# A change to a kernel

A Trainium2 kernel in raw Bass. Each change is traced through the code before it is run; then its result is given, and at the end why.

## The inputs

The reference program's inputs, by name, type and shape:

~~~text
x: float32 [1024, 128]
src: int32 [32768]
dst: int32 [32768]
edge_attr_64: float32 [32768, 64]
L0_gnn_mW1: float32 [320, 256]
L0_gnn_mb1: float32 [256]
L0_gnn_mW2: float32 [256, 256]
L0_gnn_mb2: float32 [256]
L0_gnn_mW3: float32 [256, 128]
L0_gnn_mb3: float32 [128]
L0_gnn_uW1: float32 [384, 256]
L0_gnn_ub1: float32 [256]
L0_gnn_uW2: float32 [256, 256]
L0_gnn_ub2: float32 [256]
L0_gnn_uW3: float32 [256, 128]
L0_gnn_ub3: float32 [128]
L1_gnn_W: float32 [128, 128]
L1_gnn_b: float32 [128]
~~~

## The kernel

This version passes the check below. Parts that the changes do not touch are left out, as marked.

~~~python
from contextlib import ExitStack
import concourse.bass as bass
from concourse import mybir
P = 128
ALU = mybir.AluOpType
ACT = mybir.ActivationFunctionType
F32 = mybir.dt.float32
F32R = mybir.dt.float32r
BF16 = mybir.dt.bfloat16
F16 = mybir.dt.float16
I32 = mybir.dt.int32
AX_X = mybir.AxisListType.X
LN_EPS = 1e-5
def gnn_preln_kernel(nc, x, src_cols, dst_cols, edge_attr_t, mW1, mb1, mW2, mb2_cols, mW3, mb3,
                     uW1, ub1_cols, uW2, ub2_cols, uW3, ub3, gcn_W, gcn_b, out):
    N, D = x.shape
    TILES = src_cols.shape[1]
    ED = edge_attr_t.shape[0]
    H = mW2.shape[0]
    NC = N // P
    KH = H // P
    GT = 4
    GE = GT * P
    GROUPS = TILES // GT
    HB = 512
    NH = N // HB
    HC = NC // NH
    halves_by_m = [(n, m) for n in range(NH) for m in range(KH)]
    RING = 4
    AT = 3
    PAIR_ATT = 32
    assert D == P and 2 * ED == P and H == 2 * P and GROUPS % 2 == 0
    table_a = nc.dram_tensor("table_a", [N, H], F32).ap()
    table_b = nc.dram_tensor("table_b", [N, H], F32).ap()
    with ExitStack() as ctx:
        def sb(name, shape, dt=F32):
            return ctx.enter_context(nc.sbuf_tensor(name, shape, dt))
        def sem(name):
            return ctx.enter_context(nc.semaphore(name))
        bank = [ctx.enter_context(nc.psum_tensor(f"bank{i}", [P, HB], F32)) for i in range(8)]
        acc_bank = bank[0:2]
        z1_bank = bank[2:4]
        z1t_bank = bank[4]
        z2_bank = bank[5:7]
        msg_bank = bank[7]
        tab_bank = [bank[2], bank[3], bank[0], bank[1]]
        u1_bank = [bank[2:4], bank[4:6]]
        u2_bank = [bank[6:8], bank[0:2]]
        u3_bank = bank[2:4]
        h2t_bank = bank[4:6]
        xw_bank = bank[6:8]
        agg_bank = bank[0:2]
        x_sb = sb("x_sb", [P, NC, D])
        ends_i = sb("ends_i", [P, 2, TILES], I32)
        src_i, dst_i = ends_i[:, 0, :], ends_i[:, 1, :]
        w1_sb = sb("w1_sb", [P, 2, H])
        w1e_sb = sb("w1e_sb", [P, H])
        b1_row = sb("b1_row", [1, H])
        w2_sb = sb("w2_sb", [P, KH, H])
# ... lines 60 to 62 left out
        u1_sb = sb("u1_sb", [P, 3, H])
        ub1_sb = sb("ub1_sb", [P, KH])
        u2_sb = sb("u2_sb", [P, KH, H])
        ub2_sb = sb("ub2_sb", [P, KH])
# ... lines 67 to 71 left out
        iota_h = sb("iota_h", [P, N], F16)
        ident = sb("ident", [P, P])
        ones_bf = sb("ones_bf", [P, P], BF16)
        zeros_bf = sb("zeros_bf", [P, HB], BF16)
        ones_row = sb("ones_row", [1, P])
        ones_col = sb("ones_col", [P, 1])
# ... lines 78 to 93 left out
        tab_sb = sb("tab_sb", [P, NC, 2, H])
        uh_sb = sb("uh_sb", [P, KH, N])
        xb_sb = sb("xb_sb", [P, NC, D])
        src_f = sb("src_f", [P, TILES])
# ... lines 98 to 111 left out
        oh_src_c = sb("oh_src_c", [P, GT, N], BF16)
        oh_dst_c = sb("oh_dst_c", [P, RING, GT, P], BF16)
        off_dst = sb("off_dst", [P, AT, P], F16)
        c_sb = sb("c_sb", [P, 2, N])
# ... lines 116 to 172 left out
        tab_ready = sem("tab_ready")
        tab_stored = sem("tab_stored")
        uh_psum = sem("uh_psum")
        uh_ready = sem("uh_ready")
# ... lines 177 to 181 left out
        c_hot_dve = sem("c_hot_dve")
        c_hot_act = sem("c_hot_act")
        off_made = sem("off_made")
        c_used = sem("c_used")
        c_psum = sem("c_psum")
        c_ready = sem("c_ready")
        ct_psum = sem("ct_psum")
        ct_ready = sem("ct_ready")
# ... lines 190 to 230 left out
        def exists(g):
            return not isinstance(g, int) or 0 <= g < GROUPS
        def wait(engine, semaphore, value):
            if not isinstance(value, int) or value > 0:
                engine.wait_ge(semaphore, value)
        UNUSED = GT * (RING - 1)
        def visits(engine, c):
            first_visit = engine.value_load(range_i[0:1, c, 0:1], min_val=0, max_val=NC * GROUPS)
            end_visit = engine.value_load(range_i[0:1, c, 1:2], min_val=1, max_val=NC * GROUPS)
            shift = engine.value_load(range_i[0:1, c, 2:3], min_val=-NC * GROUPS, max_val=GROUPS)
            def tile0_of(visit):
                return GT * nc.s_assert_within(
                    visit + shift, 0, GROUPS - 1,
                    skip_runtime_bounds_check_because="visits of a chunk run over its range of groups")
            return first_visit, end_visit, tile0_of
        FIRST = -3
        def run_groups(engine, group, start, after=None):
            for g in range(start, 2):
                group(g, g % 2, g // 2)
                if after and g in after:
                    after[g]()
            with engine.Fori(1, GROUPS // 2 - 2) as i:
                for b in range(2):
                    group(2 * i + b, b, i)
            for g in range(GROUPS - 4, GROUPS + 1):
                group(g, g % 2, g // 2)
        @block.sync
        def _(sp):
# ... lines 259 to 281 left out
            def load_edges(g, b):
                cols = edge_attr_t[:, bass.ds(g * GE, GE)]
                sp.dma_start(e_raw[0:ED, b, :], cols).then_inc(e_loaded[b], 16)
                sp.dma_start(e_raw[ED:P, b, :], cols).then_inc(e_loaded[b], 16)
            load_edges(0, 0)
            load_edges(1, 1)
            sp.wait_ge(tab_ready, NC)
            sp.dma_start(table_a.rearrange("(c p) n -> p c n", p=P), tab_sb[:, :, 0, :]).then_inc(tab_stored, 16)
            sp.dma_start(table_b.rearrange("(c p) n -> p c n", p=P), tab_sb[:, :, 1, :]).then_inc(tab_stored, 16)
# ... lines 291 to 294 left out
            for half in range(NH):
                sp.wait_ge(out_ready, half + 1)
                c0, c1 = half * NC // NH, (half + 1) * NC // NH
                sp.dma_start(out[c0 * P:c1 * P, :].rearrange("(c p) d -> p c d", p=P),
                             o_sb[:, c0:c1, :]).then_inc(stored, 16)
            sp.wait_ge(stored, 16 * NH)
        @block.gpsimd
        def _(pool):
            steps = [0]
            def step(ins):
                steps[0] += 1
                ins.then_inc(pool_step, 1)
                pool.wait_ge(pool_step, steps[0])
            nc.gpsimd.iota(iota_f[:, :], pattern=[[1, N]], base=0, channel_multiplier=0,
                           allow_small_or_imprecise_dtypes=True).then_inc(consts_pool, 1)
            nc.gpsimd.memset(ones_bf[:, :], 1.0).then_inc(consts_pool, 1)
            nc.gpsimd.memset(zeros_bf[:, :], 0.0).then_inc(consts_pool, 1)
            nc.gpsimd.memset(ones_row[:, :], 1.0).then_inc(consts_pool, 1)
            nc.gpsimd.memset(ones_col[:, :], 1.0).then_inc(consts_pool, 1)
            nc.gpsimd.iota(back_iota[:, :], pattern=[[-1, GROUPS]], base=GROUPS, channel_multiplier=0,
                           allow_small_or_imprecise_dtypes=True).then_inc(consts_pool, 1)
            step(nc.gpsimd.memset(ident[:, :], 0.0))
            nc.gpsimd.affine_select(out=ident[:, :], in_=ident[:, :], compare_op=ALU.not_equal, fill=1.0,
# ... lines 318 to 326 left out
            def gather_src(p, s, n):
                b, q = s // 2, s % 2
                wait(pool, z1_ready, p - 3)
                copied = p + 1
                if not isinstance(p, int):
# ... lines 332 to 341 left out
            def gather_dst(p, s, n):
                b, q = s // 2, s % 2
                landed = 16 * (n + 1)
                if not isinstance(p, int):
                    landed = pool.to_reg(landed)
                for t in range(2):
# ... lines 348 to 354 left out
            def gather_step(p, s, n):
                if not isinstance(p, int) or p + 1 < 2 * GROUPS:
                    gather_src(p + 1, (s + 1) % 4, n + (s + 1) // 4)
                gather_dst(p, s, n)
            gather_src(0, 0, 0)
            for s in range(4):
                gather_step(s, s, 0)
            with pool.Fori(1, GROUPS // 2 - 1) as i:
                for s in range(4):
                    gather_step(4 * i + s, s, i)
            for s in range(4):
                gather_step(2 * GROUPS - 4 + s, s, GROUPS // 2 - 1)
        @block.tensor
        def _(pe):
            pe.wait_ge(consts_pool, 7)
            for c in range(NC):
                if c % HC == 0:
                    pe.wait_ge(h_ready, c // HC + 1)
                mm = nc.tensor.transpose(bank[c // HC][:, (c % HC) * P:(c % HC + 1) * P], h_sb[:, c, :], ident[:, :])
                if c % HC == HC - 1:
                    mm.then_inc(ht_psum, 1)
            pe.wait_ge(chunks_marked, 1)
            marks = in_chunk.rearrange("p c (g t) -> p t (c g)", t=GT)
            for t in range(GT):
                mm = nc.tensor.matmul(bank[4][0:1, :], ones_bf[:, 0:1], marks[:, t, :], start=(t == 0),
                                      stop=(t == GT - 1))
            mm.then_inc(marks_psum, 1)
            pe.wait_ge(w_lo_ready, W1_SPLITS)
            for c in range(NC):
                if c == 0 or c == 3:
                    pe.wait_ge(h_lo_ready, 1 if c == 0 else 2)
                if c >= 4:
                    pe.wait_ge(tab_ready, c - 3)
                to = tab_bank[c % 4][:, :]
                part = slice(c * P, (c + 1) * P)
                nc.tensor.matmul(to, h_hi[:, part], w1_hi[:, :], start=True, stop=False, skip_group_check=True)
                nc.tensor.matmul(to, h_hi[:, part], w1_lo[:, :], start=False, stop=False, skip_group_check=True)
                nc.tensor.matmul(to, h_lo[:, part], w1_hi[:, :], start=False, stop=False, skip_group_check=True)
                nc.tensor.matmul(to[:, 0:H], one_r[:, :], b1_hi[:, :], start=False, stop=False, skip_group_check=True)
                nc.tensor.matmul(to[:, 0:H], one_r[:, :], b1_lo[:, :], start=False, stop=True,
                                 skip_group_check=True).then_inc(tab_psum, 1)
            pe.wait_ge(tab_ready, NC)
            pe.wait_ge(ranges_ready, 1)
            def turn_chunk(c):
                pe.wait_ge(c_ready, c + 1)
                wait(pe, ct_ready, c)
                for s in range(NC):
                    mm = nc.tensor.transpose(bank[6 + s // 4][:, (s % 4) * P:(s % 4 + 1) * P],
                                             c_sb[:, c % 2, s * P:(s + 1) * P], ident[:, :])
                mm.then_inc(ct_psum, 1)
            for c in range(NC):
                first_visit = pe.value_load(range_i[0:1, c, 0:1], min_val=0, max_val=NC * GROUPS)
                end_visit = pe.value_load(range_i[0:1, c, 1:2], min_val=1, max_val=NC * GROUPS)
                cb = bank[2 * (c % 2):2 * (c % 2) + 2]
                if c >= 2:
                    pe.wait_ge(c_ready, c - 1)
                for n in range(NH):
                    nc.tensor.matmul(cb[n][:, :], zeros_bf[:, 0:P], zeros_bf[:, :], start=True, stop=False,
                                     skip_group_check=True)
                with pe.Fori(first_visit, end_visit) as visit:
                    for j in range(GT):
                        if j == 0:
                            pe.wait_ge(c_hot_act, visit + 2)
                        pe.wait_ge(c_hot_dve, visit * GT + (j + 1))
                        for n in range(NH):
                            mm = nc.tensor.matmul(cb[n][:, :], oh_dst_c[:, visit % RING, j, :],
                                                  oh_src_c[:, j, n * HB:(n + 1) * HB],
                                                  start=False, stop=False, skip_group_check=True)
                        mm.then_inc(c_used, 1)
                for n in range(NH):
                    mm = nc.tensor.matmul(cb[n][:, :], zeros_bf[:, 0:P], zeros_bf[:, :], start=False, stop=True,
                                          skip_group_check=True)
                mm.then_inc(c_psum, 1)
                if c:
                    turn_chunk(c - 1)
            def update_of_node(k):
                m, n = k // NH, k % NH
                if k == 0:
                    pe.wait_ge(w_lo_ready, len(splits))
                    pe.wait_ge(c_ready, NC - 1)
                if k >= 2:
                    pe.wait_ge(uh_ready, k - 1)
                to = bank[k % 2][:, :]
                pairs = [x.rearrange("p (b a n) -> p b a n", a=2, n=PAIR_ATT)
                         for x in (to, h_hi[:, n * HB:(n + 1) * HB], h_lo[:, n * HB:(n + 1) * HB])]
                part = slice(m * P, (m + 1) * P)
                for j, (w, x) in enumerate(((u_node_hi, h_hi), (u_node_lo, h_hi), (u_node_hi, h_lo))):
                    nc.tensor.matmul(to, w[:, 0, part], x[:, n * HB:(n + 1) * HB], start=(j == 0), stop=False,
                                     skip_group_check=True)
                for w, x in ((u_node_hi, 1), (u_node_lo, 1), (u_node_hi, 2)):
                    for a in range(2):
                        mm = nc.tensor.matmul(pairs[0][:, :, a, :], w[:, 1, part], pairs[x][:, :, 1 - a, :],
                                              start=False, stop=(w is u_node_hi and x == 2), skip_group_check=True)
                mm.then_inc(uh_psum, 1)
            def first_layer(g, b, q):
                if q == 0:
                    pe.wait_ge(e_ready, g + 1)
                for t in range(2):
                    ee = e_hl[:, b, (2 * q + t) * P:(2 * q + t + 1) * P]
                    to = z1_bank[q][:, t * H:(t + 1) * H]
                    nc.tensor.matmul(to, ee, w1e_hi[:, :], start=(t == 0), stop=False, skip_group_check=True)
                    mm = nc.tensor.matmul(to, ee, w1e_lo[:, :], start=False, stop=True, skip_group_check=True)
                mm.then_inc(z1_psum, 1)
            def transpose_pair(g, q):
                wait(pe, z1_ready, 2 * g + q + 1)
                wait(pe, h1_lo_ready, 2 * g + q)
                for k in range(KH):
                    for t in range(2):
                        mm = nc.tensor.transpose(z1t_bank[:, (2 * k + t) * P:(2 * k + t + 1) * P],
                                                 z1_sb[:, q, t, k * P:(k + 1) * P], ident[:, :])
                mm.then_inc(z1t_psum, 1)
            def second_layer(g, b, m):
                if m == 0:
                    pe.wait_ge(h1_lo_ready, 2 * g + 2)
                wait(pe, h2_ready, 2 * g + m - 1)
                parts = [(w, a, k) for w, a in ((w2_hi, h1_hi), (w2_lo, h1_hi), (w2_hi, h1_lo)) for k in range(KH)]
                for n, (w, a, k) in enumerate(parts):
                    mm = nc.tensor.matmul(z2_bank[m][:, :], w[:, k, m * P:(m + 1) * P], a[:, b, k, :],
                                          start=(n == 0), stop=(n == len(parts) - 1))
                mm.then_inc(z2_psum, 1)
            def messages(g, tiles):
                if tiles[0] == 0:
                    pe.wait_ge(h2_ready, 2 * g + 2)
                    wait(pe, m_lo_ready, g)
                for t in tiles:
                    for k in range(KH):
                        mm = nc.tensor.matmul(msg_bank[:, t * D:(t + 1) * D], h2_sb[:, k, t * P:(t + 1) * P],
                                              w3_sb[:, k, :], start=(t == 0 and k == 0), stop=(k == KH - 1),
                                              skip_group_check=True)
                mm.then_inc(m_psum, 1)
            def scatter(g, b, t):
                if t == 0:
                    pe.wait_ge(m_lo_ready, g + 1)
                pe.wait_ge(inc_ready, GT * g + (t + 1))
                for part in (m_hi, m_lo):
                    for n in range(NH):
                        mm = nc.tensor.matmul(acc_bank[n][:, :], part[:, b, t, :], inc[:, t, n * HB:(n + 1) * HB],
                                              start=False, stop=False, skip_group_check=True)
                mm.then_inc(scattered, 1)
            def start_sums():
                pe.wait_ge(cb3_ready, 1)
                for c in range(NC):
                    nc.tensor.matmul(acc_bank[c // 4][:, (c % 4) * P:(c % 4 + 1) * P], cb3[:, c, :], ident[:, :],
                                     start=(c % 4 == 0), stop=False, skip_group_check=True)
            def group(g, b, i):
                now, nxt, ahead, past = exists(g), exists(g + 1), exists(g + 2), exists(g - 1)
                if now:
                    second_layer(g, b, 0)
                if nxt:
                    transpose_pair(g + 1, 0)
                if now:
                    second_layer(g, b, 1)
                if past:
                    scatter(g - 1, 1 - b, 0)
                if nxt:
                    transpose_pair(g + 1, 1)
                if past:
                    scatter(g - 1, 1 - b, 1)
                if now:
                    messages(g, (0, 1))
                if ahead:
                    first_layer(g + 2, b, 0)
                if now:
                    messages(g, (2, 3))
                if ahead:
                    first_layer(g + 2, b, 1)
                if past:
                    scatter(g - 1, 1 - b, 2)
                    scatter(g - 1, 1 - b, 3)
                if isinstance(g, int) and g == 0:
                    start_sums()
            def before_first_layer():
                update_of_node(0)
                update_of_node(1)
                pe.wait_ge(c_ready, NC)
            def before_second_layer():
                update_of_node(2)
                update_of_node(3)
                pe.wait_ge(ct_ready, NC)
                pe.wait_ge(uh_ready, KH * NH)
            run_groups(pe, group, FIRST, {-3: before_first_layer, -2: lambda: turn_chunk(NC - 1),
                                          -1: before_second_layer})
            for n, m in halves_by_m:
                if m == 0:
                    pe.wait_ge(sum_ready[n], 1)
                nc.tensor.matmul(u1_bank[n][m][:, :], u1_sb[:, 1, m * P:(m + 1) * P], sum_t[:, n * HB:(n + 1) * HB],
                                 start=True, stop=True).then_inc(u1_psum, 1)
            for n, m in halves_by_m:
                if m == 0:
                    pe.wait_ge(u1_ready, KH * (n + 1))
                for kk in range(KH):
                    mm = nc.tensor.matmul(u2_bank[n][m][:, :], u2_sb[:, kk, m * P:(m + 1) * P],
                                          uh_sb[:, kk, n * HB:(n + 1) * HB], start=(kk == 0), stop=(kk == KH - 1))
                mm.then_inc(u2_psum, 1)
            for c in range(NC):
                if c % HC == 0:
                    pe.wait_ge(u2_ready, KH * (c // HC + 1))
                for kk in range(KH):
                    mm = nc.tensor.matmul(u3_bank[c // HC][:, (c % HC) * D:(c % HC + 1) * D],
                                          u_a[:, kk, c * P:(c + 1) * P], u3_sb[:, kk, :],
                                          start=(kk == 0 and c % HC == 0), stop=(kk == KH - 1), skip_group_check=True)
                mm.then_inc(u3_psum, 1)
            def turn_h(n):
                pe.wait_ge(h2n_ready, n + 1)
                for c in range(n * HC, (n + 1) * HC):
                    mm = nc.tensor.transpose(h2t_bank[n][:, (c % HC) * P:(c % HC + 1) * P], h_sb[:, c, :], ident[:, :])
                mm.then_inc(h2t_psum, 1)
            def times_w(n):
                pe.wait_ge(h2t_ready, n + 1)
                for c in range(n * HC, (n + 1) * HC):
                    mm = nc.tensor.matmul(xw_bank[n][:, (c % HC) * D:(c % HC + 1) * D], h_t[:, c * P:(c + 1) * P],
                                          gw_sb[:, :], start=(c % HC == 0), stop=True, skip_group_check=True)
                mm.then_inc(xw_psum, 1)
            def aggregate(n, chunks):
                pe.wait_ge(y_ready, n + 1)
                for c in chunks:
                    for s in range(n * HC, (n + 1) * HC):
                        mm = nc.tensor.matmul(agg_bank[c // HC][:, (c % HC) * D:(c % HC + 1) * D],
                                              ct_sb[:, s, c * P:(c + 1) * P], y_sb[:, s, :],
                                              start=(s == 0 and c % HC == 0), stop=(s == NC - 1), skip_group_check=True)
                    if n == NH - 1:
                        mm.then_inc(agg_psum, 1)
            turn_h(0)
# ... lines 578 to 584 left out
        def _(act):
# ... lines 586 to 591 left out
            nc.scalar.activation(root[:, 0, :], root[:, 0, :], ACT.Sqrt).then_inc(std_ready, 1)
            for n in range(NH):
                act.wait_ge(ht_psum, n + 1)
                nc.scalar.activation(h_hi[:, n * HB:(n + 1) * HB], bank[n][:, :], ACT.Relu).then_inc(h_hi_ready, 1)
            for c in range(NC):
                act.wait_ge(tab_psum, c + 1)
                nc.scalar.copy(tab_sb[:, c, :, :].rearrange("p t n -> p (t n)"), tab_bank[c % 4][:, :]).then_inc(tab_ready, 1)
            act.wait_ge(ld_w, 16 * 14)
            nc.scalar.activation(u_node[:, 1, :], u1_sb[:, 2, :], ACT.Copy, scale=-1.0).then_inc(u_node_ready, 1)
# ... lines 601 to 605 left out
            def split_edges(g, b, n):
                act.wait_ge(e_loaded[b], 32 * (n + 1))
                wait(act, z1_psum, 2 * (g - 1))
                nc.scalar.copy(e_hl[:, b, :], e_raw[:, b, :]).then_inc(e_cast, 1)
            def relu_pair(g, b, q):
                act.wait_ge(z1t_psum, 2 * g + q + 1)
                wait(act, z2_psum, 2 * g - 2)
                nc.scalar.activation(h1_hi[:, b, :, q * 2 * P:(q + 1) * 2 * P],
                                     z1t_bank[:, :].rearrange("p (k e) -> p k e", k=KH), ACT.Relu).then_inc(h1_hi_ready, 1)
            def relu_second(g, m):
                act.wait_ge(z2_psum, 2 * g + m + 1)
                wait(act, m_psum, 2 * g)
                nc.scalar.activation(h2_sb[:, m, :], z2_bank[m][:, :], ACT.Relu, bias=b2_sb[:, m:m + 1]).then_inc(h2_ready, 1)
            def distance(g, t):
                wait(act, inc_ready, GT * g + (t - 3))
                nc.scalar.activation(dist[:, t, :], iota_h[:, :], ACT.Abs,
                                     bias=neg_mid[:, bass.ds(g * GT + t, 1)]).then_inc(dist_ready, 1)
            def high_messages(g, b):
                act.wait_ge(m_psum, 2 * g + 2)
                wait(act, scattered, GT * (g - 1))
                nc.scalar.copy(m_hi[:, b, :, :].rearrange("p t d -> p (t d)"), msg_bank[:, :]).then_inc(m_hi_ready, 1)
            def group(g, b, i):
                now, nxt = exists(g), exists(g + 1)
                if now:
                    relu_second(g, 0)
                if nxt:
                    relu_pair(g + 1, 1 - b, 0)
                if now:
                    relu_second(g, 1)
                    distance(g, 1)
                if nxt:
                    relu_pair(g + 1, 1 - b, 1)
                if exists(g + 3):
                    split_edges(g + 3, 1 - b, i + 1 + b)
                if now:
                    distance(g, 2)
                    high_messages(g, b)
                    distance(g, 3)
                if nxt:
                    distance(g + 1, 0)
            for g in (FIRST, FIRST + 1):
                group(g, g % 2, g // 2)
            def chunk_rows(c):
                first_visit, end_visit, tile0_of = visits(act, c)
                with act.Fori(first_visit, end_visit) as visit:
                    tile0 = tile0_of(visit)
                    act.wait_ge(c_hot_act, visit + 1)
                    for j in range(AT):
                        nc.scalar.activation(off_dst[:, j, :], iota_h[:, c * P:(c + 1) * P], ACT.Abs,
                                             bias=neg_dst[:, bass.ds(tile0 + j, 1)]).then_inc(off_made, 1)
                    act.wait_ge(off_made, AT * visit + AT)
                    act.wait_ge(c_used, visit * GT + 1)
                    nc.scalar.activation(oh_dst_c[:, visit % RING, 0:AT, :], off_dst[:, :, :], ACT.Relu,
                                         bias=ones_col[:, :], scale=-1.0).then_inc(c_hot_act, 1)
            def counts_out(c):
                act.wait_ge(c_psum, c + 1)
                wait(act, ct_psum, c - 1)
                for n in range(NH):
                    cp = nc.scalar.activation(c_sb[:, c % 2, n * HB:(n + 1) * HB], bank[2 * (c % 2) + n][:, :],
                                              ACT.Copy, accum_out=deg_in2[:, c, n:n + 1])
                cp.then_inc(c_ready, 1)
            def transpose_out(c):
                act.wait_ge(ct_psum, c + 1)
                for n in range(NH):
                    cp = nc.scalar.copy(ct_sb[:, 4 * n:4 * n + 4, c * P:(c + 1) * P],
                                        bank[6 + n][:, :].rearrange("p (s d) -> p s d", s=4))
                cp.then_inc(ct_ready, 1)
            nc.scalar.copy(off_dst[:, 0, 0:1], ones_col[:, :]).then_inc(c_hot_act, 1)
            act.wait_ge(mids_ready, 1)
            act.wait_ge(ranges_ready, 1)
            for c in range(NC):
                chunk_rows(c)
                if c >= 2:
                    transpose_out(c - 2)
                if c >= 1:
                    counts_out(c - 1)
            counts_out(NC - 1)
            transpose_out(NC - 2)
            def take_update(k):
                m, n = k // NH, k % NH
                act.wait_ge(uh_psum, k + 1)
                nc.scalar.activation(uh_sb[:, m, n * HB:(n + 1) * HB], bank[k % 2][:, :], ACT.Identity,
                                     bias=ub1_sb[:, m:m + 1]).then_inc(uh_ready, 1)
            take_update(0)
            take_update(1)
            transpose_out(NC - 1)
            def rest_of_update():
                take_update(2)
                take_update(3)
            run_groups(act, group, FIRST + 2, {-1: rest_of_update})
            act.wait_ge(scattered, GT * GROUPS)
            nc.scalar.copy(sum_t[:, 0:HB], acc_bank[0][:, :]).then_inc(sum_ready[0], 1)
            for k, (n, m) in enumerate(halves_by_m):
                act.wait_ge(u1_added, k + 1)
                nc.scalar.activation(uh_sb[:, m, n * HB:(n + 1) * HB], uh_sb[:, m, n * HB:(n + 1) * HB],
                                     ACT.Relu).then_inc(u1_ready, 1)
            for k, (n, m) in enumerate(halves_by_m):
                act.wait_ge(u2_psum, k + 1)
                nc.scalar.activation(u_a[:, m, n * HB:(n + 1) * HB], u2_bank[n][m][:, :], ACT.Relu,
                                     bias=ub2_sb[:, m:m + 1]).then_inc(u2_ready, 1)
            for n in range(NH):
                half = slice(n * HC, (n + 1) * HC)
                act.wait_ge(var2_ready, n + 1)
                nc.scalar.activation(root[:, :, half], root[:, :, half], ACT.Sqrt).then_inc(std2_ready, 1)
            for n in range(NH):
                act.wait_ge(h2t_psum, n + 1)
                nc.scalar.activation(h_t[:, n * HB:(n + 1) * HB], h2t_bank[n][:, :], ACT.Relu).then_inc(h2t_ready, 1)
            for n in range(NH):
                half = slice(n * HC, (n + 1) * HC)
                act.wait_ge(pre_ready, n + 1)
                nc.scalar.activation(o_sb[:, half, :], o_sb[:, half, :], ACT.Gelu).then_inc(gelu_ready, 1)
        @block.vector
        def _(dve):
            steps = [0]
            def step(ins):
                steps[0] += 1
                ins.then_inc(dve_step, 1)
            def settle():
                dve.wait_ge(dve_step, steps[0])
            def row_stats(rows, chunks, ready):
                for c in chunks:
                    step(nc.vector.bn_stats(stats[:, c, :], rows[:, c, :]))
                settle()
                for c in chunks:
                    step(nc.vector.bn_aggr(mv[:, c, :], stats[:, c, :]))
                settle()
                part = slice(chunks[0], chunks[-1] + 1)
                nc.vector.tensor_scalar(root[:, 0, part], mv[:, part, 1], LN_EPS, None, ALU.add).then_inc(ready, 1)
            def normalise(rows, chunks, roots, final):
                part = slice(chunks[0], chunks[-1] + 1)
                step(nc.vector.reciprocal(inv_root[:, 0:roots, part], root[:, 0:roots, part]))
                settle()
                for c in chunks:
                    hh = nc.vector.tensor_scalar(h_sb[:, c, :], rows[:, c, :], mv[:, c, 0:1], rstd[:, c:c + 1],
                                                 ALU.subtract, ALU.mult)
                hh.then_inc(final, 1)
# ... lines 742 to 811 left out
            def low_edges(g, b):
                dve.wait_ge(e_cast, g + 1)
                nc.vector.tensor_tensor(e_hl[ED:P, b, :], e_raw[ED:P, b, :], e_hl[ED:P, b, :].bitcast(F32),
                                        ALU.subtract).then_inc(e_ready, 1)
            def add_gathered(g, b, q, n):
                dve.wait_ge(z1_psum, 2 * g + q + 1)
                for t in range(2):
                    dve.wait_ge(gb_done[b][2 * q + t], 16 * (n + 1))
                wait(dve, z1t_psum, 2 * g + q - 1)
                nc.vector.tensor_tensor(z1_sb[:, q, :, :].rearrange("p t n -> p (t n)"), z1_bank[q][:, :],
                                        g_sb[:, b, 2 * q:2 * q + 2, :].rearrange("p t n -> p (t n)"),
                                        ALU.add).then_inc(z1_ready, 1)
            def low_pair(g, b, q):
                dve.wait_ge(h1_hi_ready, 2 * g + q + 1)
                part = slice(q * 2 * P, (q + 1) * 2 * P)
                nc.vector.scalar_tensor_tensor(h1_lo[:, b, :, part], z1t_bank[:, :].rearrange("p (k e) -> p k e", k=KH),
                                               0.0, h1_hi[:, b, :, part].bitcast(F32), ALU.max,
                                               ALU.subtract).then_inc(h1_lo_ready, 1)
            def low_messages(g, b):
                dve.wait_ge(m_hi_ready, g + 1)
                nc.vector.tensor_tensor(m_lo[:, b, :, :].rearrange("p t d -> p (t d)"), msg_bank[:, :],
                                        m_hi[:, b, :, :].rearrange("p t d -> p (t d)").bitcast(F32),
                                        ALU.subtract).then_inc(m_lo_ready, 1)
            def incidence(g, t):
                dve.wait_ge(dist_ready, GT * g + (t + 1))
                wait(dve, scattered, GT * g + (t - 3))
                tile = bass.ds(g * GT + t, 1)
                nc.vector.tensor_scalar(inc[:, t, :], dist[:, t, :], half_gap[:, tile], times[:, tile],
                                        ALU.is_equal, ALU.mult).then_inc(inc_ready, 1)
            def group(g, b, i):
                now, nxt, ahead, past = exists(g), exists(g + 1), exists(g + 2), exists(g - 1)
                if past:
                    incidence(g - 1, 2)
                    incidence(g - 1, 3)
                if nxt:
                    low_pair(g + 1, 1 - b, 0)
                if now:
                    incidence(g, 0)
                if nxt:
                    low_pair(g + 1, 1 - b, 1)
                if exists(g + 3):
                    low_edges(g + 3, 1 - b)
                if ahead:
                    add_gathered(g + 2, b, 0, i + 1)
                if now:
                    incidence(g, 1)
                if ahead:
                    add_gathered(g + 2, b, 1, i + 1)
                if now:
                    low_messages(g, b)
            def starts_in_node(c):
                dve.wait_ge(ct_ready, c + 1)
                step(nc.vector.tensor_reduce(deg_out2[:, c, :], ct_sb[:, :, c * P:(c + 1) * P], AX_X, ALU.add))
            def degrees():
                for c in range(NC - 3, NC):
                    starts_in_node(c)
                step(nc.vector.tensor_tensor(deg_in[:, :], deg_in2[:, :, 0], deg_in2[:, :, 1], ALU.add))
                settle()
                step(nc.vector.tensor_reduce(deg_out[:, :], deg_out2[:, :, :].rearrange("p c s -> p s c"), AX_X, ALU.add))
                step(nc.vector.tensor_scalar(root[:, 1, :], deg_in[:, :], 1.0, None, ALU.add))
                settle()
                step(nc.vector.tensor_tensor(cnt[:, :], deg_in[:, :], deg_out[:, :], ALU.add))
                settle()
                for c in range(NC):
                    cb = nc.vector.tensor_scalar(cb3[:, c, :], b3_all[:, :], cnt[:, c:c + 1], None, ALU.mult)
                cb.then_inc(cb3_ready, 1)
            group(FIRST, FIRST % 2, FIRST // 2)
            nc.vector.memset(oh_src_c[:, 0, :], 0.0).then_inc(c_used, UNUSED)
            nc.vector.tensor_copy(range_i[:, :, 3], hi_f[:, :]).then_inc(ranges_ready, 1)
            dve.wait_ge(ranges_ready, 1)
            for c in range(NC):
                if c >= 3:
                    starts_in_node(c - 3)
                first_visit, end_visit, tile0_of = visits(dve, c)
                with dve.Fori(first_visit, end_visit) as visit:
                    tile0 = tile0_of(visit)
                    dve.wait_ge(c_used, visit * GT + 1)
                    for j in range(AT, GT):
                        nc.vector.tensor_scalar(oh_dst_c[:, visit % RING, j, :], iota_h[:, c * P:(c + 1) * P],
                                                dst_f[:, bass.ds(tile0 + j, 1)], None, ALU.is_equal)
                    for j in range(GT):
                        dve.wait_ge(c_used, visit * GT + (UNUSED - GT + j + 1))
                        nc.vector.tensor_scalar(oh_src_c[:, j, :], iota_h[:, :],
                                                src_f[:, bass.ds(tile0 + j, 1)], None,
                                                ALU.is_equal).then_inc(c_hot_dve, 1)
            run_groups(dve, group, FIRST + 1, {-1: degrees})
            dve.wait_ge(scattered, GT * GROUPS)
            nc.vector.tensor_copy(sum_t[:, HB:N], acc_bank[1][:, :]).then_inc(sum_ready[1], 1)
            for k, (n, m) in enumerate(halves_by_m):
                dve.wait_ge(u1_psum, k + 1)
                nc.vector.tensor_tensor(uh_sb[:, m, n * HB:(n + 1) * HB], u1_bank[n][m][:, :],
                                        uh_sb[:, m, n * HB:(n + 1) * HB], ALU.add).then_inc(u1_added, 1)
            chunks_of = [range(n * HC, (n + 1) * HC) for n in range(NH)]
            def residual(n):
                half = slice(n * HC, (n + 1) * HC)
                dve.wait_ge(u3_psum, HC * (n + 1))
                step(nc.vector.tensor_tensor(x1_sb[:, half, :].rearrange("p c d -> p (c d)"), u3_bank[n][:, :],
                                             xb_sb[:, half, :].rearrange("p c d -> p (c d)"), ALU.add))
            dve.wait_ge(xb_ready, 1)
            residual(0)
            settle()
# ... lines 913 to 918 left out
            normalise(x1_sb, chunks_of[1], 2, h2n_ready)
            for n in range(NH):
                dve.wait_ge(xw_psum, n + 1)
                for c in chunks_of[n]:
                    yy = nc.vector.tensor_scalar(y_sb[:, c, :], xw_bank[n][:, (c % HC) * D:(c % HC + 1) * D],
                                                 dinv[:, c:c + 1], None, ALU.mult)
                yy.then_inc(y_ready, 1)
            dve.wait_ge(y_ready, NH)
            for c in range(NC):
                step(nc.vector.scalar_tensor_tensor(o_sb[:, c, :], y_sb[:, c, :], dinv[:, c:c + 1], gb_all[:, :],
                                                    ALU.mult, ALU.add))
            settle()
            for n in range(NH):
                dve.wait_ge(agg_psum, HC * (n + 1))
                for c in chunks_of[n]:
                    pre = nc.vector.scalar_tensor_tensor(o_sb[:, c, :], agg_bank[n][:, (c % HC) * D:(c % HC + 1) * D],
                                                         dinv[:, c:c + 1], o_sb[:, c, :], ALU.mult, ALU.add)
                pre.then_inc(pre_ready, 1)
            for n in range(NH):
                half = slice(n * HC, (n + 1) * HC)
                dve.wait_ge(gelu_ready, n + 1)
                nc.vector.tensor_tensor(o_sb[:, half, :], o_sb[:, half, :], x1_sb[:, half, :],
                                        ALU.add).then_inc(out_ready, 1)
def kernel(**inputs):
    import numpy as np
    import concourse.bacc as bacc
    from concourse.bass_utils import run_bass_kernel_spmd
    a = {k: np.asarray(v) for k, v in inputs.items()}
    tiles = a["src"].shape[0] // P
    def columns(v, n):
        return np.ascontiguousarray(v.reshape(-1, n).T)
    def row(v):
        return np.ascontiguousarray(v.reshape(1, -1))
    L = "L0_gnn_"
# ... lines 953 to 967 left out
    args = [nc.dram_tensor(k, list(v.shape), mybir.dt.from_np(v.dtype), kind="ExternalInput").ap()
            for k, v in arrays.items()]
    out = nc.dram_tensor("out", list(a["x"].shape), F32, kind="ExternalOutput").ap()
# ... lines 971 to 974 left out
~~~

## The check

Each version is built for the chip and then run in the instruction-level simulator with its race detector on. The run must end, and the outputs must be finite and agree with the reference within bounds. A version can fail by a data race, a semaphore race, a deadlock, NaN or inf, wrong values, a read of memory that it has not written, or a refusal by the build. The simulator fills memory that was never written with NaN and refuses most reads of bytes that still belong to an earlier tile.

## Change 1, to the kernel above

~~~diff
--- before.py
+++ after.py
@@ -39,9 +39,9 @@
             return ctx.enter_context(nc.semaphore(name))
         bank = [ctx.enter_context(nc.psum_tensor(f"bank{i}", [P, HB], F32)) for i in range(8)]
         acc_bank = bank[0:2]
-        z1_bank = bank[2:4]
-        z1t_bank = bank[4]
-        z2_bank = bank[5:7]
+        z1_bank = bank[4:6]
+        z1t_bank = bank[2]
+        z2_bank = [bank[3], bank[6]]
         msg_bank = bank[7]
         tab_bank = [bank[2], bank[3], bank[0], bank[1]]
         u1_bank = [bank[2:4], bank[4:6]]
@@ -393,45 +393,11 @@
                 nc.tensor.matmul(to[:, 0:H], one_r[:, :], b1_hi[:, :], start=False, stop=False, skip_group_check=True)
                 nc.tensor.matmul(to[:, 0:H], one_r[:, :], b1_lo[:, :], start=False, stop=True,
                                  skip_group_check=True).then_inc(tab_psum, 1)
-            pe.wait_ge(tab_ready, NC)
-            pe.wait_ge(ranges_ready, 1)
-            def turn_chunk(c):
-                pe.wait_ge(c_ready, c + 1)
-                wait(pe, ct_ready, c)
-                for s in range(NC):
-                    mm = nc.tensor.transpose(bank[6 + s // 4][:, (s % 4) * P:(s % 4 + 1) * P],
-                                             c_sb[:, c % 2, s * P:(s + 1) * P], ident[:, :])
-                mm.then_inc(ct_psum, 1)
-            for c in range(NC):
-                first_visit = pe.value_load(range_i[0:1, c, 0:1], min_val=0, max_val=NC * GROUPS)
-                end_visit = pe.value_load(range_i[0:1, c, 1:2], min_val=1, max_val=NC * GROUPS)
-                cb = bank[2 * (c % 2):2 * (c % 2) + 2]
-                if c >= 2:
-                    pe.wait_ge(c_ready, c - 1)
-                for n in range(NH):
-                    nc.tensor.matmul(cb[n][:, :], zeros_bf[:, 0:P], zeros_bf[:, :], start=True, stop=False,
-                                     skip_group_check=True)
-                with pe.Fori(first_visit, end_visit) as visit:
-                    for j in range(GT):
-                        if j == 0:
-                            pe.wait_ge(c_hot_act, visit + 2)
-                        pe.wait_ge(c_hot_dve, visit * GT + (j + 1))
-                        for n in range(NH):
-                            mm = nc.tensor.matmul(cb[n][:, :], oh_dst_c[:, visit % RING, j, :],
-                                                  oh_src_c[:, j, n * HB:(n + 1) * HB],
-                                                  start=False, stop=False, skip_group_check=True)
-                        mm.then_inc(c_used, 1)
-                for n in range(NH):
-                    mm = nc.tensor.matmul(cb[n][:, :], zeros_bf[:, 0:P], zeros_bf[:, :], start=False, stop=True,
-                                          skip_group_check=True)
-                mm.then_inc(c_psum, 1)
-                if c:
-                    turn_chunk(c - 1)
             def update_of_node(k):
                 m, n = k // NH, k % NH
                 if k == 0:
                     pe.wait_ge(w_lo_ready, len(splits))
-                    pe.wait_ge(c_ready, NC - 1)
+                    pe.wait_ge(tab_ready, NC)
                 if k >= 2:
                     pe.wait_ge(uh_ready, k - 1)
                 to = bank[k % 2][:, :]
@@ -446,6 +412,8 @@
                         mm = nc.tensor.matmul(pairs[0][:, :, a, :], w[:, 1, part], pairs[x][:, :, 1 - a, :],
                                               start=False, stop=(w is u_node_hi and x == 2), skip_group_check=True)
                 mm.then_inc(uh_psum, 1)
+            for k in range(KH * NH):
+                update_of_node(k)
             def first_layer(g, b, q):
                 if q == 0:
                     pe.wait_ge(e_ready, g + 1)
@@ -504,6 +472,8 @@
                     transpose_pair(g + 1, 0)
                 if now:
                     second_layer(g, b, 1)
+                if isinstance(g, int) and g == 1:
+                    start_sums()
                 if past:
                     scatter(g - 1, 1 - b, 0)
                 if nxt:
@@ -521,19 +491,47 @@
                 if past:
                     scatter(g - 1, 1 - b, 2)
                     scatter(g - 1, 1 - b, 3)
-                if isinstance(g, int) and g == 0:
-                    start_sums()
-            def before_first_layer():
-                update_of_node(0)
-                update_of_node(1)
-                pe.wait_ge(c_ready, NC)
+            pe.wait_ge(ranges_ready, 1)
+            for g in (FIRST, FIRST + 1):
+                group(g, g % 2, g // 2)
+            pe.wait_ge(uh_ready, KH * NH)
+            def turn_chunk(c):
+                pe.wait_ge(c_ready, c + 1)
+                wait(pe, ct_ready, c)
+                for s in range(NC):
+                    mm = nc.tensor.transpose(bank[6 + s // 4][:, (s % 4) * P:(s % 4 + 1) * P],
+                                             c_sb[:, c % 2, s * P:(s + 1) * P], ident[:, :])
+                mm.then_inc(ct_psum, 1)
+            for c in range(NC):
+                first_visit = pe.value_load(range_i[0:1, c, 0:1], min_val=0, max_val=NC * GROUPS)
+                end_visit = pe.value_load(range_i[0:1, c, 1:2], min_val=1, max_val=NC * GROUPS)
+                cb = bank[2 * (c % 2):2 * (c % 2) + 2]
+                if c >= 2:
+                    pe.wait_ge(c_ready, c - 1)
+                for n in range(NH):
+                    nc.tensor.matmul(cb[n][:, :], zeros_bf[:, 0:P], zeros_bf[:, :], start=True, stop=False,
+                                     skip_group_check=True)
+                with pe.Fori(first_visit, end_visit) as visit:
+                    for j in range(GT):
+                        if j == 0:
+                            pe.wait_ge(c_hot_act, visit + 2)
+                        pe.wait_ge(c_hot_dve, visit * GT + (j + 1))
+                        for n in range(NH):
+                            mm = nc.tensor.matmul(cb[n][:, :], oh_dst_c[:, visit % RING, j, :],
+                                                  oh_src_c[:, j, n * HB:(n + 1) * HB],
+                                                  start=False, stop=False, skip_group_check=True)
+                        mm.then_inc(c_used, 1)
+                for n in range(NH):
+                    mm = nc.tensor.matmul(cb[n][:, 0:2], zeros_bf[:, 0:P], zeros_bf[:, 0:2], start=False, stop=True,
+                                          skip_group_check=True)
+                mm.then_inc(c_psum, 1)
+                if c:
+                    turn_chunk(c - 1)
+            pe.wait_ge(c_ready, NC)
             def before_second_layer():
-                update_of_node(2)
-                update_of_node(3)
+                turn_chunk(NC - 1)
                 pe.wait_ge(ct_ready, NC)
-                pe.wait_ge(uh_ready, KH * NH)
-            run_groups(pe, group, FIRST, {-3: before_first_layer, -2: lambda: turn_chunk(NC - 1),
-                                          -1: before_second_layer})
+            run_groups(pe, group, FIRST + 2, {-1: before_second_layer})
             for n, m in halves_by_m:
                 if m == 0:
                     pe.wait_ge(sum_ready[n], 1)
@@ -643,6 +641,11 @@
                     distance(g, 3)
                 if nxt:
                     distance(g + 1, 0)
+            for k in range(KH * NH):
+                m, n = k // NH, k % NH
+                act.wait_ge(uh_psum, k + 1)
+                nc.scalar.activation(uh_sb[:, m, n * HB:(n + 1) * HB], bank[k % 2][:, :], ACT.Identity,
+                                     bias=ub1_sb[:, m:m + 1]).then_inc(uh_ready, 1)
             for g in (FIRST, FIRST + 1):
                 group(g, g % 2, g // 2)
             def chunk_rows(c):
@@ -681,18 +684,8 @@
                     counts_out(c - 1)
             counts_out(NC - 1)
             transpose_out(NC - 2)
-            def take_update(k):
-                m, n = k // NH, k % NH
-                act.wait_ge(uh_psum, k + 1)
-                nc.scalar.activation(uh_sb[:, m, n * HB:(n + 1) * HB], bank[k % 2][:, :], ACT.Identity,
-                                     bias=ub1_sb[:, m:m + 1]).then_inc(uh_ready, 1)
-            take_update(0)
-            take_update(1)
             transpose_out(NC - 1)
-            def rest_of_update():
-                take_update(2)
-                take_update(3)
-            run_groups(act, group, FIRST + 2, {-1: rest_of_update})
+            run_groups(act, group, FIRST + 2)
             act.wait_ge(scattered, GT * GROUPS)
             nc.scalar.copy(sum_t[:, 0:HB], acc_bank[0][:, :]).then_inc(sum_ready[0], 1)
             for k, (n, m) in enumerate(halves_by_m):
@@ -863,7 +856,7 @@
                 dve.wait_ge(ct_ready, c + 1)
                 step(nc.vector.tensor_reduce(deg_out2[:, c, :], ct_sb[:, :, c * P:(c + 1) * P], AX_X, ALU.add))
             def degrees():
-                for c in range(NC - 3, NC):
+                for c in range(NC - 2, NC):
                     starts_in_node(c)
                 step(nc.vector.tensor_tensor(deg_in[:, :], deg_in2[:, :, 0], deg_in2[:, :, 1], ALU.add))
                 settle()
@@ -880,8 +873,10 @@
             nc.vector.tensor_copy(range_i[:, :, 3], hi_f[:, :]).then_inc(ranges_ready, 1)
             dve.wait_ge(ranges_ready, 1)
             for c in range(NC):
-                if c >= 3:
-                    starts_in_node(c - 3)
+                if c >= 2:
+                    starts_in_node(c - 2)
+                if c == 2:
+                    group(FIRST + 1, (FIRST + 1) % 2, (FIRST + 1) // 2)
                 first_visit, end_visit, tile0_of = visits(dve, c)
                 with dve.Fori(first_visit, end_visit) as visit:
                     tile0 = tile0_of(visit)
@@ -894,7 +889,7 @@
                         nc.vector.tensor_scalar(oh_src_c[:, j, :], iota_h[:, :],
                                                 src_f[:, bass.ds(tile0 + j, 1)], None,
                                                 ALU.is_equal).then_inc(c_hot_dve, 1)
-            run_groups(dve, group, FIRST + 1, {-1: degrees})
+            run_groups(dve, group, FIRST + 2, {0: degrees})
             dve.wait_ge(scattered, GT * GROUPS)
             nc.vector.tensor_copy(sum_t[:, HB:N], acc_bank[1][:, :]).then_inc(sum_ready[1], 1)
             for k, (n, m) in enumerate(halves_by_m):
~~~

### Trace

1. Diff, hunk by hunk.
 - Bank map: z1 moves from banks 2,3 to 4,5; z1t from 4 to 2; z2 from 5,6 to 3,6.
 - PE: the counting loop leaves its place after the tables. `update_of_node(0)` now waits `tab_ready` instead of `c_ready`, and all four updates run at once (banks 0,1, `uh_psum`).
 - PE group: `start_sums` moves from the end of g=0 into g=1, before scatter.
 - PE: groups -3 and -2 run, then `uh_ready`, then the counting loop with a two-column closing matmul, then `c_ready` NC. `turn_chunk(NC - 1)` moves into `before_second_layer`, keyed -1.
 - ACT: the four uh copies move ahead of group -3; `run_groups(act, group, FIRST + 2)` has no hook.
 - DVE: `starts_in_node(c - 2)` from c=2; group -2 runs at c==2; `degrees` covers two chunks and is keyed 0.

2. Sizes. The bank uses `bank[6 + s // 4]` and `tab_bank[c % 4]`, with HB=512 and eight chunks in two halves, give N=1024, NC=8, NH=2, HC=4, KH=2. FIRST=-3. No SBUF tensor grows.

3. Does the early update reuse banks 0,1 too soon? Tables used banks 2,3,0,1; `pe.wait_ge(tab_ready, NC)` at k=0 covers the copies out. For k=2, `uh_ready` >= 1 means bank 0 was read; for k=3, `uh_ready` >= 2. Counting then starts after `pe.wait_ge(uh_ready, KH * NH)`. On ACT, `uh_psum` depends on `w_lo_ready`, `h_lo_ready` and `tab_ready`; the ACT increments printed for that path come earlier. The fills of `w_lo_ready` lie in omitted lines. The banks are ordered.

4. Does z1 in bank 4 overwrite the marks product? PE waits `ranges_ready` before group -2, and that increment follows `hi_f`, the range result. The lines reading bank 4 are left out; nothing printed contradicts this. Group -3 on PE emits nothing, since -3 to -1 do not exist. Group -2 emits `first_layer(0, 0, 0)` and `(0, 0, 1)` into banks 4,5, which neither counting (0 to 3) nor turning (6,7) uses.

5. Does closing only columns 0:2 leave the counts unreadable? The output [128,2] matches a 128-column stationary and a moving operand of width 2, adding zero. `c_psum` rides on the last matmul, and the Trainium skill's tensor engine page states that matmuls complete in program order. The scatter sums are likewise read with `stop=False` everywhere. Values are unchanged.

6. DVE at the top of chunk c: can `starts_in_node(c - 2)` be satisfied? It waits `ct_ready` >= c-1, so `transpose_out(c - 2)`. On ACT that call stands after `chunk_rows(c)`. ACT visit v needs `c_used` >= 4v+1. With DVE stopped at first visit V0, PE can reach at most 12+4·V0. Visit V0+2 needs 4·V0+9 and passes; V0+3 needs 4·V0+13 and does not. A chunk from 2 onward with four or more visits therefore stalls all three engines. A chunk with three or fewer gets through. The number of visits depends on the data, so this is a possible hang, not yet a certain one.

7. Next place: `turn_chunk(NC - 1)`, assuming step 6 gets through. Inside the PE loop `if c: turn_chunk(c - 1)` turns chunks 0 to 6, so `ct_psum` stands at 7. The eighth increment comes only from `before_second_layer`, which `run_groups` calls after `group(-1)`: `group(g, g % 2, g // 2)` precedes `after[g]()`.

8. What does PE group -1 need? `nxt` is exists(0), true; `now` and `past` are false.
 - `transpose_pair(0, 0)`: `z1_ready` >= 1, given by DVE's group -2 at c==2; the `h1_lo_ready` value is 0, so no wait is issued. It fills bank 2 and increments `z1t_psum` to 1.
 - `transpose_pair(0, 1)`: `wait(pe, h1_lo_ready, 2 * g + q)` gives `h1_lo_ready` >= 1.
 PE stops there until the first low pair is done, as z1t is a single bank.

9. Who raises `h1_lo_ready` to 1? Only DVE's `low_pair(0, ., 0)`, in its group -1, with `dve.wait_ge(h1_hi_ready, 1)`. `h1_hi_ready` is raised by ACT's `relu_pair(0, ., 0)`. On ACT that belongs to group -1: group -2 has nxt = exists(-1), false. So it first occurs in `run_groups(act, group, FIRST + 2)`.

10. What precedes this on ACT? `counts_out(NC - 1)`, `transpose_out(NC - 2)`, `transpose_out(NC - 1)`, in that order. The last does `act.wait_ge(ct_psum, 8)`. Each engine executes its own stream, so ACT cannot reach `relu_pair` before this wait is met.

11. Does anything break the loop? PE waits `h1_lo_ready` 1 inside group -1; DVE waits `h1_hi_ready` 1; ACT waits `ct_psum` 8; that increment sits behind PE's group -1. Could the loop body have turned chunk 7? Its last trip, c=7, turns 6. Could `h1_lo_ready` have been raised earlier? The printed increment is solely in `low_pair`, and DVE's earlier groups -3 and -2 have nxt false. In the old version, the -2 hook called `turn_chunk(NC - 1)` before group -1, with ACT's `transpose_out(NC - 1)` equally ahead of group -1; that ordering was what let ACT go on. The cycle needs no particular data.

12. Remaining places, briefly. `degrees` after DVE's group 0 sets `cb3_ready`; PE's group 0 has no scatter, so DVE can finish group 0, and PE waits for it only in g=1 before `scatter(0, 0, 0)`. `deg_out2` receives 0 to 5 in the loop and 6, 7 in `degrees`. Banks 3 and 6 for z2 come after `c_ready` NC and `ct_ready` NC. None of these would fail earlier.

13. Weighing. The hang of step 6 may come first if a chunk has four visits; otherwise the cycle of steps 8 to 11 comes on every schedule. Both end as instructions waiting on each other for ever, and no race, NaN or refusal was found before them. The forecast is a deadlock.

Verdict before the run: it deadlocks (chance of passing: 3 in 100).

### Result

The version deadlocked.

~~~text
DeadlockException: Deadlock detected!
simulate(): machine quiescent with 8 timeline(s) still parked — deadlock:
  Core 0: DVE waits for ACT, ACT waits for PE, PE waits for DVE.
  The program has branches, so an instruction said to be still to come may never run.
  Core 0: DVE is stuck at I-3356 (TensorReduce, kernel.py:857): ct_ready (Sem134) is 0 and must be >= 1. ACT I-2273 (TensorCopy, kernel.py:673) would add 1, but comes 5 instructions after I-4522, where ACT is stuck; 7 more instructions would add to it.
  Core 0: ACT is stuck at I-4522 (FusedRegOps, just before kernel.py:661): c_used (Sem130) is 84 and must be >= 85. PE I-754 (Matmult, kernel.py:520) would add 1, but comes 2 instructions after I-4444, where PE is stuck; 23 more instructions would add to it.
  Core 0: PE is stuck at I-4444 (FusedRegOps, just before kernel.py:520): c_hot_dve (Sem127) is 72 and must be >= 73. DVE I-3428 (TensorScalarPtr, kernel.py:889) would add 1, but comes 23 instructions after I-3356, where DVE is stuck; 23 more instructions would add to it.
  Core 0: SP is stuck at I-4417 (FusedRegOps, just before kernel.py:284): e_ready (Sem156) is 1 and must be >= 2. DVE I-3358 (TensorTensor, kernel.py:807) would add 1, but comes 1 instruction after I-3356, where DVE is stuck; 6 more instructions would add to it.
  Core 0: PL is stuck at I-206 (TensorCopy, kernel.py:333): z1_ready (Sem158) is 0 and must be >= 1. DVE I-3362 (TensorTensor, kernel.py:814) would add 1, but comes 3 instruction
~~~

## Trying a fix

Step 6 found this: DVE needs `ct_ready` 1 at c=2; with V0=18, PE lacks `c_hot_dve` 73 and ACT lacks `c_used` 85 at visit 21. DVE must take counts one chunk later. Steps 7 to 11 found a second cycle; `turn_chunk(NC - 1)` must precede group -1.

~~~diff
--- before.py
+++ after.py
@@ -529,6 +529,6 @@
                     turn_chunk(c - 1)
             pe.wait_ge(c_ready, NC)
+            turn_chunk(NC - 1)
             def before_second_layer():
-                turn_chunk(NC - 1)
                 pe.wait_ge(ct_ready, NC)
             run_groups(pe, group, FIRST + 2, {-1: before_second_layer})
@@ -857,5 +857,5 @@
                 step(nc.vector.tensor_reduce(deg_out2[:, c, :], ct_sb[:, :, c * P:(c + 1) * P], AX_X, ALU.add))
             def degrees():
-                for c in range(NC - 2, NC):
+                for c in range(NC - 3, NC):
                     starts_in_node(c)
                 step(nc.vector.tensor_tensor(deg_in[:, :], deg_in2[:, :, 0], deg_in2[:, :, 1], ALU.add))
@@ -874,6 +874,6 @@
             dve.wait_ge(ranges_ready, 1)
             for c in range(NC):
-                if c >= 2:
-                    starts_in_node(c - 2)
+                if c >= 3:
+                    starts_in_node(c - 3)
                 if c == 2:
                     group(FIRST + 1, (FIRST + 1) % 2, (FIRST + 1) // 2)
~~~

At chunk c, DVE now waits only for `transpose_out(c - 3)`, which ACT reaches after `chunk_rows(c - 1)`. Chunks 0 to 4 are summed in the loop and 5 to 7 in `degrees`. The last turn uses banks 6 and 7, and needs `c_ready` 8 and `ct_ready` 7, both available before ACT's group -1. The two-column closing matmul and left-out lines remain a small risk of a hidden race; no further cycle shows in the printed code. Chance of passing: 88 in 100.

The patched version passed the check.

The pass confirms the three edits together; none was tested alone, and the patched version was not run on a chip. They cure both cycles. Given up are the one-chunk-earlier `starts_in_node(c - 2)` and the turn of chunk 7 behind PE's group -1. The forecast's "DVE now waits only for `transpose_out(c - 3)`" is too narrow: at c=2 that call is absent, and group -2 waits for `e_cast`, `z1_psum` and `gb_done`.

## Why change 1 failed

The rule comes from the code's order of waits: before it makes its tiles of the current chunk, DVE may wait only for a `transpose_out` copy that ACT reaches without them. ACT needs them through PE's `c_used`, whose spare credit of 12 covers the chunk's first three visits. A copy that stands after `chunk_rows(c)` on ACT is therefore out of reach when the chunk has four or more visits. The older lag of three chunks waits for a copy that stands before `chunk_rows(c)`, so it is safe for any number of visits.

For the second cycle, PE must turn the last chunk before a group that needs ACT's work behind that turn; the old -2 hook did so.

By the code's waits a chip would hang too with this data (not run).

The trace in hindsight. Step 6 decided the reported stall. The result settles its open doubt: chunk 2 has at least four visits, so the stall came before the cycle of steps 8 to 11. That second cycle follows from the printed code, but no run reached it. Step 3 on `w_lo_ready` and step 4 on the readers of bank 4 rested partly on left-out lines.

To carry over. When a wait inside a producer's loop is moved one chunk earlier, find where the other engine issues its increment and count how many visits the ring's spare credit lets that engine run without the producer. When a call becomes a hook that runs after a group, check that the group does not need work that stands behind the wait for that call on the engine waiting for it.
